# A change to a kernel

A Trainium2 kernel in raw Bass for eight cores. Each change is traced through the code before it is run; then its result is given, and at the end why.

## The inputs

The reference program's inputs, by name, type and shape, before any split over the cores:

~~~text
x: float32 [2, 512, 1024]
ctx_4096: float32 [2, 1024, 1024]
L0_attn_Wq: float32 [1024, 1024]
L0_attn_Wk: float32 [1024, 1024]
L0_attn_Wv: float32 [1024, 1024]
L0_attn_Wo: float32 [1024, 1024]
L0_xattn_x1_scale: float32 [1]
L0_xattn_x1_zp: float32 [1]
L0_xattn_x2_scale: float32 [1]
L0_xattn_x2_zp: float32 [1]
L0_ffn_gate_w: float32 [2752, 1024]
L0_ffn_up_w: float32 [2752, 1024]
L0_ffn_down_w: float32 [1024, 2752]
L0_ffn_gate_a: float32 [16, 1024]
L0_ffn_gate_b: float32 [2752, 16]
L0_ffn_up_a: float32 [16, 1024]
L0_ffn_up_b: float32 [2752, 16]
L0_ffn_down_a: float32 [16, 2752]
L0_ffn_down_b: float32 [1024, 16]
~~~

## The kernel

This version passes the check below. Parts that the changes do not touch are left out, as marked.

~~~python
import numpy as np
import concourse.bass as bass
from concourse import mybir
F32 = mybir.dt.float32
F32R = mybir.dt.float32r
BF16 = mybir.dt.bfloat16
FP16 = mybir.dt.float16
ALU = mybir.AluOpType
ACT = mybir.ActivationFunctionType
AX = mybir.AxisListType
NCORES = 8
P = 128
BATCH, SEQ, D = 2, 512, 1024
NK = D // P
KC = SEQ // P
NH, HD = 32, 32
HG = P // HD
NG = NH // HG
HALF = 512
HH = HALF // HD
FH = 2752
NM = (FH + P - 1) // P
RANK = 16
R3 = 96
EPS = 1e-5
SM_SCALE = np.float32(1.0) / np.sqrt(np.float32(HD))
P_SCALE = 8192.0
ROUND = float(1.5 * 2 ** 23)
QMID, QMAX = 128.0, 255.0
KCH = 4
NB = (FH + HALF - 1) // HALF
LASTW = FH - (NB - 1) * HALF
DW = D + RANK
DCOL = ((0, 346, 346), (346, 348, 348), (694, 346, 330))
LAST_BANKS = (2, 0, 1)
TURN_T2, FIRST_LORA = 9, 3
SLOT = 2 * DW
PROJ = [(kind, h, i) for kind, h in (("v", 0), ("q", 0), ("v", 1), ("q", 1), ("k", 0), ("k", 1)) for i in range(2)]
K0 = 8
O0 = len(PROJ)
NATT = O0 + 4
def _ffn_chunks():
# ... lines 43 to 60 left out
FFN, GATE, UP, DOWN = _ffn_chunks()
NCH = NATT + len(FFN)
NW = 5
BASE_RAW = 5
EXT_RAW = 8
LOW = ["G" if c < 2 or O0 <= c < NATT else "V" for c in range(NCH)]
RAW_CYCLE = ["e4", "b1", "e0", "e1", "e2", "e3", "b2", "b3", "e5", "e6", "e7", "b4", "b0"]
def raw_slot(c):
    return f"b{c % BASE_RAW}" if c < NATT else RAW_CYCLE[(c - NATT) % len(RAW_CYCLE)]
RAW_USERS = {}
for _c in range(NCH):
    RAW_USERS.setdefault(raw_slot(_c), []).append(_c)
def low_count(c):
    return sum(e == LOW[c] for e in LOW[:c + 1])
QUARTERS = 4
SCORE_LAG, TURN_LAG, AV_LAG = 7, 9, 10
SUM_LAG, NORM_LAG = 14, 15
HIGH_SLOT = {O0 - 1: 2, O0: 16, O0 + 1: 20, O0 + 2: 24, O0 + 3: 28, O0 + 4: 36, O0 + 5: 40}
OUT_SLOT = [32, 33, 34, 35, 38, 39, 42, 45]
RESIDUAL_SLOT = [36, 37]
KEY_SLOTS = QUARTERS * NG
NSLOT = OUT_SLOT[-1] + 1
WARM = (140, 20, 65)
def at_slot(i, lag):
    n = (i - lag) // HG
    return n if (i - lag) % HG == 0 and 0 <= n < NG else None
def scored(i):
    first = i - SCORE_LAG
    return (first, first + 1) if first % 2 == 0 and 0 <= first < NH else ()
def loaded_count(c):
    users = RAW_USERS[raw_slot(c)]
    return sum(32 if K0 <= n < O0 else 16 for n in users[:users.index(c) + 1])
UNITS = [(0, 0), (0, 1), (1, 0), (1, 1), (0, 2), (0, 3), (1, 2), (1, 3)]
UNITS += [(c, t) for c in range(2, NCH) if not K0 <= c < O0 for t in range(KC if c in (4, 5) else 1)]
def used_count(c, t=None):
    return max(i for i, unit in enumerate(UNITS) if unit[0] == c and t in (None, unit[1])) + 1
def project_count(kind, h, t):
    return used_count(PROJ.index((kind, h, 1)), t)
def wait(eng, sem, count):
    if count > 0:
        eng.wait_ge(sem, count)
class Memory:
    def __init__(self, nc, start):
        self.nc, self.top = nc, start
    def new(self, name, shape, dt):
        size = int(np.prod(shape[1:])) * (2 if dt in (BF16, FP16) else 4)
        at = self.top
        self.top += -(-size // 32) * 32
        return self.nc.alloc_sbuf_tensor_at(name, shape, dt, offset=at), at
    def over(self, at, name, shape, dt):
        return self.nc.alloc_sbuf_tensor_at(name, shape, dt, offset=at)
def build_program(nc):
    x_in = nc.dram_tensor("x", (KC, P, D), F32, kind="ExternalInput").ap()
    ctx_in = nc.dram_tensor("ctx", (NK, P, D), F32, kind="ExternalInput").ap()
    tab_in = nc.dram_tensor("tab", (P, P + 2 * HD + 2 * KC * HD), F32, kind="ExternalInput").ap()
    quant_in = nc.dram_tensor("quant", (4,), F32, kind="ExternalInput").ap()
    watt = nc.dram_tensor("watt", (NATT, P, KCH, HALF), F32, kind="ExternalInput").ap()
    wgu = nc.dram_tensor("wgu", (2 * 2 * (NB - 1), P, KCH, HALF), F32, kind="ExternalInput").ap()
    wgl = nc.dram_tensor("wgl", (2, P, KCH, 2 * LASTW), F32, kind="ExternalInput").ap()
    wdown = nc.dram_tensor("wdown", (NM, P, DW), F32, kind="ExternalInput").ap()
    gu_a = nc.dram_tensor("gu_a", (P, NK, R3), F32, kind="ExternalInput").ap()
    gu_b = nc.dram_tensor("gu_b", (R3, 2, FH), F32, kind="ExternalInput").ap()
    down_b = nc.dram_tensor("down_b", (R3, D), F32, kind="ExternalInput").ap()
    out = nc.dram_tensor("out", (P, D), F32, kind="ExternalOutput").ap()
    mem = Memory(nc, 1152)
    xT_hi, at_region = mem.new("xT_hi", [P, NK, SEQ], F32R)
    xT_lo, _ = mem.new("xT_lo", [P, NK, SEQ], F32R)
# ... lines 128 to 130 left out
    kT_hi, _ = mem.new("kT_hi", [P, 2, SEQ], F32R)
    kT_lo, _ = mem.new("kT_lo", [P, 2, SEQ], F32R)
    vp[1], at_v1 = mem.new("vp1", [P, KC, HH, 3 * HD], BF16)
    NCR = 3
# ... lines 135 to 140 left out
    for i in range(BASE_RAW):
        one, at = mem.new(f"base_raw{i}", [P, SLOT], F32)
        base_raw.append(one)
        base_lo.append(mem.over(at, f"base_lo{i}", [P, SLOT], F32R))
    w_hi, _ = mem.new("w_hi", [P, NW, SLOT], F32R)
    q2, at_q2 = mem.new("q2", [P, NK, D], BF16)
    gb_st = [mem.over(at_q2 + 8 * HALF * i, f"gb_st{i}", [R3, 2, HALF], F32R) for i in range(2)]
# ... lines 148 to 153 left out
    NPT = 3
    pT_hi, at_pT = mem.new("pT_hi", [P, NPT, KC * P], FP16)
    pT_lo, _ = mem.new("pT_lo", [P, NPT, KC * P], FP16)
    NPROB = 3
    prob, _ = mem.new("prob", [P, NPROB, SEQ], F32)
    c_raw = [mem.over(at_pT + 4 * D * i, f"c_raw{i}", [P, D], F32) for i in range(NCR)]
    assert 4 * D * NCR <= 4 * NPT * KC * P + 4 * NPROB * SEQ
    xtile = [mem.over(at_v1 + 4 * D * t if t < 3 else at_keys, f"xtile{t}", [P, D], F32) for t in range(KC)]
    assert 4 * D * 3 <= 2 * KC * HH * 3 * HD and 4 * D <= 8 * SEQ
    a_raw = mem.over(at_pT, "a_raw", [P, NK, R3], F32)
# ... lines 164 to 168 left out
    gb_raw = [mem.over(at_rope + 8 * HALF * i, f"gb_raw{i}", [R3, 2, HALF], F32) for i in range(2)]
    xres, _ = mem.new("xres", [P, D], F32)
    attn, at_attn = mem.new("attn", [P, D], F32)
    xn = mem.over(at_attn, "xn", [P, D], F32)
# ... lines 173 to 177 left out
    NHT = HALF // P
    hT_hi = mem.over(at_aT, "hT_hi", [P, 2, NHT, P], F32R)
    hT_lo = mem.over(at_aT_lo, "hT_lo", [P, 2, NHT, P], F32R)
    colsum, _ = mem.new("colsum", [P, D], F32)
# ... lines 182 to 184 left out
    tab, _ = mem.new("tab_sb", [P, P + 2 * HD + 2 * KC * HD], F32)
    ident_b, _ = mem.new("ident_b", [P, P], BF16)
    ones, _ = mem.new("ones", [P, P], BF16)
    t2, _ = mem.new("t2", [P, R3], F32)
    t2_st, _ = mem.new("t2_st", [R3, P], F32R)
    scal, _ = mem.new("scal", [P, 13], F32)
    stats, _ = mem.new("stats", [P, KC + 2, 2, 6], F32)
    mv, _ = mem.new("mv", [P, KC + 2, 2], F32)
    var, _ = mem.new("var", [P, KC + 2], F32)
    dev, _ = mem.new("dev", [P, KC + 2], F32)
    rstd, _ = mem.new("rstd", [P, KC + 2], F32)
    newt, _ = mem.new("newt", [P, KC + 2], F32)
    neg_max, _ = mem.new("neg_max", [P, NH], F32)
    sums, _ = mem.new("sums", [P, NH], F32)
    rinv, _ = mem.new("rinv", [P, NH], F32)
    warm, _ = mem.new("warm", [P, 2], F32)
    eps, _ = mem.new("eps", [P, 1], F32)
    unround, _ = mem.new("unround", [P, 1], F32)
    shift, _ = mem.new("shift", [P, KC + 2], F32)
    ident = tab[:, 0:P]
    cos_q, sin_q = tab[:, P:P + HD], tab[:, P + HD:P + 2 * HD]
    cos_sin_k = tab[:, P + 2 * HD:].rearrange("p (s t d) -> p s t d", s=2, d=HD)
    swap = [(d + HD // 2) % HD for d in range(HD)]
    S1, Z1, S2, Z2, R1, R2, D1, D2, S12, S12D1, KDD, CSC, CBI = (scal[:, i:i + 1] for i in range(13))
    bank = [nc.alloc_psum_tensor(f"bank{i}", [P, HALF], F32) for i in range(8)]
    def raw(c):
        s = raw_slot(c)
        return (base_raw if s[0] == "b" else ext_raw)[int(s[1:])]
    def low(c):
        s = raw_slot(c)
        return (base_lo if s[0] == "b" else ext_lo)[int(s[1:])]
    def high_count(c):
        return (w_hi_made, c) if c else (first_hi_made, 1)
    def chunk_done(c):
        return (keys_made, 2 * (c - K0) + 2) if K0 <= c < O0 else (used, used_count(c))
    def width(c):
        if c < NATT:
            return KCH * HALF
        kind, b, _ = FFN[c - NATT]
        return {"g": KCH * HALF, "u": KCH * HALF, "gu": KCH * 2 * LASTW}.get(kind, 2 * DW)
    def chunk_source(c):
        if c < NATT:
            return watt[c]
        kind, b, i = FFN[c - NATT]
        if kind in "gu" and kind != "gu":
            return wgu[4 * b + 2 * (kind == "u") + i]
        return wgl[i] if kind == "gu" else None
    sem = nc.alloc_semaphore
    x_loaded = [[sem(f"x_loaded{t}_{h}") for h in range(2)] for t in range(KC)]
    tab_loaded, quant_loaded = sem("tab_loaded"), sem("quant_loaded")
    c_loaded = [sem(f"c_loaded{i}") for i in range(NCR)]
    raw_loaded = {s: sem(f"raw_loaded_{s}") for s in RAW_USERS}
    a_loaded, db_loaded = sem("a_loaded"), sem("db_loaded")
    gb_loaded = [sem(f"gb_loaded{i}") for i in range(2)]
    stored = sem("stored")
    first_hi_made, w_hi_made, used = sem("first_hi_made"), sem("w_hi_made"), sem("used")
    low_made = {"V": sem("low_made_vector"), "G": sem("low_made_pool")}
    dve_seq, const_made, eps_made, scal_made = (sem(n) for n in ("dve_seq", "const_made", "eps_made", "scal_made"))
    ln_var, ln_dev, ln_rstd = sem("ln_var"), sem("ln_dev"), sem("ln_rstd")
    ln_x = [sem("ln_x_by_vector"), sem("ln_x_by_scalar")]
    x_turned, x_hi_made, x_lo_made = sem("x_turned"), sem("x_hi_made"), sem("x_lo_made")
    rope_ab, rope_c = sem("rope_ab"), sem("rope_c")
    angles_made, angles_turned, rope_k_made, keys_made, k_swapped, k_sin, k_cos, k_sum, k_hi, k_lo = (sem(n) for n in (
        "angles_made", "angles_turned", "rope_k_made", "keys_made", "k_swapped", "k_sin", "k_cos", "k_sum", "k_hi", "k_lo"))
    rope_turned, rope_hi, rope_lo = sem("rope_turned"), sem("rope_hi"), sem("rope_lo")
    v1_made, v_rest, v2_made, v3_made = (sem(n) for n in ("v1_made", "v_rest", "v2_made", "v3_made"))
    c_scaled, c_rounded, c_coded = sem("c_scaled"), sem("c_rounded"), sem("c_coded")
    score_done, max_made, exp_done = sem("score_done"), sem("max_made"), sem("exp_done")
    p_turned, p_hi_made, p_lo_made, av_done = (sem(n) for n in ("p_turned", "p_hi_made", "p_lo_made", "av_done"))
# ... lines 254 to 266 left out
    X_BANK = [(6, 7), (4, 5)]
    Q_BANK = [4, 7]
    S_BANK = [4, 5]
    O_BANK = 7
    Y_BANK = [0, 1]
    P_BANK = [6, 2]
    A_BANK = 3
    C_BANK = [2, 3]
    D_BANK = [5, 6, 7]
    L_BANK = [5, 6, 0]
    H_BANK = 4
    def p_bank(i):
        return P_BANK[i % 2]
    def gate_bank(b):
        return 2 * (b % 2)
    def up_bank(b):
        return 2 * (b % 2) + (b < NB - 1)
    def block_width(b):
        return HALF if b < NB - 1 else LASTW
    block = nc.Block()
    with block:
        @block.sync
        def _(sp):
            def load_chunk(c):
                s = raw_slot(c)
                n = RAW_USERS[s].index(c)
                if n > 0:
                    sp.wait_ge(*chunk_done(RAW_USERS[s][n - 1]))
                elif s[0] == "e":
                    i = int(s[1:])
                    if i <= 3:
                        sp.wait_ge(keys_made, NG)
                    if i in (3, 4):
                        sp.wait_ge(av_done, HH)
                    elif i == 5:
                        sp.wait_ge(score_done, NH)
                        sp.wait_ge(av_done, HH)
                    elif i > 5:
                        sp.wait_ge(av_done, NH)
                src = chunk_source(c)
                if K0 <= c < O0:
                    pair = c - K0
                    at = slice(2 * P * (pair % 2), 2 * P * (pair % 2 + 1))
                    for i in range(2):
                        sp.dma_start(raw(c)[:, 8 * P * i:8 * P * (i + 1)].rearrange("p (k c) -> p k c", k=KCH),
                                     watt[K0 + 2 * (pair // 2) + i][:, :, at]).then_inc(raw_loaded[s], 16)
                elif src is not None:
                    sp.dma_start(raw(c)[:, 0:width(c)], src.rearrange("p k c -> p (k c)")).then_inc(raw_loaded[s], 16)
                else:
                    _, b, i = FFN[c - NATT]
                    m = NHT * b + 2 * i
                    sp.dma_start(raw(c)[:, :].rearrange("p (m c) -> p m c", m=2),
                                 wdown[m:m + 2].rearrange("m p c -> p m c")).then_inc(raw_loaded[s], 16)
            def load_context(i):
                wait(sp, c_coded, i - NCR + 1)
                sp.dma_start(c_raw[i % NCR][:, :], ctx_in[i]).then_inc(c_loaded[i % NCR], 16)
            def load_gu_b(b):
                n = block_width(b)
                if b < 2:
                    sp.wait_ge(rope_turned, 2)
                else:
                    sp.wait_ge(gb_lo, b - 1)
                sp.dma_start(gb_raw[b % 2][:, :, 0:n], gu_b[:, :, b * HALF:b * HALF + n]).then_inc(gb_loaded[b % 2], 16)
            for t in range(KC):
                for h in range(2):
                    cols = slice(h * HALF, (h + 1) * HALF)
                    sp.dma_start((xtile[t] if t else xres)[:, cols], x_in[t][:, cols]).then_inc(x_loaded[t][h], 16)
                if t == 1:
                    sp.dma_start(tab[:, :], tab_in).then_inc(tab_loaded, 16)
                    load_chunk(0)
                    load_chunk(1)
            load_chunk(2)
            sp.dma_start(scal[:, 0:4], quant_in.partition_broadcast(P)).then_inc(quant_loaded, 16)
            load_chunk(3)
            for i in range(NCR):
                load_context(i)
            for c in range(4, 9):
                load_chunk(c)
            load_context(NCR)
# ... lines 346 to 351 left out
            load_gu_b(1)
            after_attention = NATT + RAW_CYCLE.index("e6")
            for c in range(NATT, NCH):
                if c == after_attention:
                    sp.wait_ge(av_done, NH)
                    sp.dma_start(a_raw[:, :, :], gu_a).then_inc(a_loaded, 16)
                if c == NATT + len(RAW_CYCLE):
                    sp.wait_ge(prod_done, 2)
                    sp.dma_start(db_raw[:, :], down_b).then_inc(db_loaded, 16)
                for b in range(2, NB):
                    if c == min(GATE[b] - 8 + len(RAW_CYCLE), NCH - 1):
                        load_gu_b(b)
                load_chunk(c)
            for i, j in enumerate(LAST_BANKS):
                at, _, n = DCOL[j]
                sp.wait_ge(y_done, i + 1)
                sp.dma_start(out[:, at:at + n], xres[:, at:at + n]).then_inc(stored, 16)
            sp.wait_ge(stored, 16 * len(DCOL))
        @block.tensor
        def _(pe):
            def weights_hi(c):
                pe.wait_ge(*high_count(c))
            def weights_lo(c):
                pe.wait_ge(low_made[LOW[c]], low_count(c))
            def weights(c, n):
                return (w_hi[:, c % NW, 0:KCH * n].rearrange("p (k c) -> p k c", k=KCH),
                        low(c)[:, 0:KCH * n].rearrange("p (k c) -> p k c", k=KCH))
            def product(c, dst, s_hi, s_lo, n, start, stop, parts=(0, 1, 2)):
                hi, lo = weights(c, n)
                for part in parts:
                    s, w = ((s_hi, hi), (s_lo, hi), (s_hi, lo))[part]
                    if part == 2:
                        weights_lo(c)
                    for k in range(KCH):
                        last = pe.matmul(dst, s(k), w[:, k, :], start=(start and part == 0 and k == 0),
                                         stop=(stop and part == 2 and k == KCH - 1))
                return last
            def project(c, t, parts=(0, 1, 2)):
                kind, h, i = PROJ[c]
                dst = bank[Q_BANK[h] if kind == "q" else t][:, :]
                last = product(c, dst, lambda k: xT_hi[:, KCH * i + k, t * P:(t + 1) * P],
                               lambda k: xT_lo[:, KCH * i + k, t * P:(t + 1) * P], HALF, i == 0, i == 1, parts)
                if 2 in parts:
                    last.then_inc(used, 1)
            def turn_x(t):
                for h in range(2):
                    pe.wait_ge(ln_x[t % 2], 2 * (t // 2) + h + 1)
                    wait(pe, x_lo_made, 2 * (t - 2) + h + 1 if t >= 2 else 0)
                    for k in range(KCH):
                        last = pe.transpose(bank[X_BANK[t % 2][h]][:, k * P:(k + 1) * P],
                                            xtile[t][:, (KCH * h + k) * P:(KCH * h + k + 1) * P], ident)
                    last.then_inc(x_turned, 1)
            def project_keys(g, quarter):
                c = K0 + g // 2
                if quarter == 0:
                    weights_hi(c)
                    if g < 2:
                        pe.wait_ge(v_rest, KC + g + 1)
                    else:
                        pe.wait_ge(k_lo, g - 1)
                hi, lo = (w.rearrange("p (k c) -> p k c", k=NK)
                          for w in (w_hi[:, c % NW, 0:KCH * HALF], low(c)[:, 0:KCH * HALF]))
                steps = [(w, x, k) for w, x in ((hi, xT_hi), (hi, xT_lo), (lo, xT_hi)) for k in range(NK)]
                n = len(steps) // QUARTERS
# ... lines 416 to 423 left out
            def turn_angles():
                pe.wait_ge(angles_made, 2)
                for i in range(2):
                    for t in range(KC):
                        last = pe.transpose(bank[5 + i][:, t * P:(t + 1) * P],
                                            angles[:, i, t, :, :].rearrange("p j d -> p (j d)"), ident)
                    last.then_inc(angles_turned, 1)
            def turn_rope(h):
                pe.wait_ge(rope_c, h + 1)
                for g in range(HALF // P):
                    last = pe.transpose(bank[Q_BANK[h]][:, g * P:(g + 1) * P],
                                        rope[:, h, 0, g * P:(g + 1) * P], ident)
                last.then_inc(rope_turned, 1)
            def score(pair):
# ... lines 438 to 442 left out
                for n, (q, k) in enumerate(((qT_hi, kT_hi), (qT_hi, kT_lo), (qT_lo, kT_hi))):
                    for i in pair:
                        rows = slice(HD * (i % HG), HD * (i % HG + 1))
                        last = pe.matmul(bank[S_BANK[i % 2]][:, :], q[rows, g, :], k[rows, g % 2, :],
                                         start=(n == 0), stop=(n == 2))
                        if n == 2:
                            last.then_inc(score_done, 1)
            def turn_prob(i):
                pe.wait_ge(exp_done, i + 1)
                wait(pe, p_lo_made, i - 1)
                if i == 1:
                    pe.wait_ge(v_rest, 2 * KC)
                for c in range(KC):
                    last = pe.transpose(bank[p_bank(i)][:, c * P:(c + 1) * P],
                                        prob[:, i % NPROB, c * P:(c + 1) * P], ident)
                last.then_inc(p_turned, 1)
            def attend(i):
# ... lines 460 to 467 left out
                for c in range(KC):
                    high = (pT_hi, 3 * HD)
                    low = (pT_lo, 2 * HD)
                    for part, n in ((high, low) if c == 0 else (low, high)):
                        last = pe.matmul(dst[:, 0:n], part[:, i % NPT, c * P:(c + 1) * P], vp[i // HH][:, c, i % HH, 0:n],
                                         start=(c == 0 and n == 3 * HD), stop=(c == KC - 1 and n == 3 * HD))
                last.then_inc(av_done, 1)
            def turn_attn(g):
                pe.wait_ge(o_normed, g + 1)
                if g == 0:
                    pe.wait_ge(v_rest, 2 * KC)
                wait(pe, a_lo_made, g)
                pe.transpose(bank[A_BANK][:, 0:P], attn[:, g * P:(g + 1) * P], ident).then_inc(a_turned, 1)
            def output_product(g):
# ... lines 482 to 484 left out
                for h in range(2):
                    c, k = O0 + 2 * (g // KCH) + h, g % KCH
                    if k == 0:
                        weights_hi(c)
                        weights_lo(c)
                    hi, lo = weights(c, HALF)
                    for part, (a, w) in enumerate(((aT_hi, hi), (aT_lo, hi), (aT_hi, lo))):
                        last = pe.matmul(bank[Y_BANK[h]][:, :], a[:, g, :], w[:, k, :], start=(g == 0 and part == 0),
                                         stop=(g == NG - 1 and part == 2))
                    if k == KCH - 1:
                        last.then_inc(used, 1)
            def add_residual(h):
                pe.wait_ge(x_loaded[0][h], 16)
                pe.matmul(bank[Y_BANK[h]][:, :], ident, xres[:, h * HALF:(h + 1) * HALF], start=False, stop=False)
            def column_sums(h, part):
                for k in range(KCH * part, KCH * (part + 1)):
                    last = pe.matmul(bank[S_BANK[h]][:, :], ones[:, :], q2[:, k, h * HALF:(h + 1) * HALF],
                                     start=(k == 0), stop=(k == NK - 1))
                if part == 1:
                    last.then_inc(col_done, 1)
            def keep_warm(n, idle_bank):
                for _ in range(n):
                    pe.matmul(bank[idle_bank][:, 0:P], ones[:, :], ones[:, :], start=True, stop=True)
            pe.wait_ge(const_made, 1)
            keep_warm(WARM[0], 0)
            pe.wait_ge(tab_loaded, 16)
            turn_x(0)
            slot = 0
            turn_x(1)
            for pair in ((0, 1), (2, 3)):
                for c in range(2):
                    for t in pair:
                        pe.wait_ge(x_hi_made, 2 * t + PROJ[c][2] + 1)
                        weights_hi(c)
                        project(c, t, (0,))
                        pe.wait_ge(x_lo_made, 2 * t + PROJ[c][2] + 1)
                        project(c, t, (1,))
                for c in range(2):
                    for t in pair:
                        project(c, t, (2,))
                    if pair[0] == 0:
                        turn_x(2 + c)
            for c in range(2, K0):
                weights_hi(c)
                if PROJ[c][0] == "q":
                    project(c, 0)
# ... lines 531 to 540 left out
            for i in range(NSLOT):
# ... lines 542 to 553 left out
                if i in RESIDUAL_SLOT:
                    add_residual(RESIDUAL_SLOT.index(i))
                if i in OUT_SLOT:
                    output_product(OUT_SLOT.index(i))
                if i == OUT_SLOT[-2] + 1:
                    pe.wait_ge(c_coded, NK)
# ... lines 560 to 563 left out
            column_sums(1, 1)
            keep_warm(WARM[1], 2)
            for h in range(2):
                pe.wait_ge(coded, h + 1)
# ... lines 568 to 571 left out
            for h in range(2):
# ... lines 573 to 582 left out
                last.then_inc(prod_done, 1)
            keep_warm(WARM[2], 7)
            for h in range(2):
                pe.wait_ge(ln_x[0], KC + h + 1)
# ... lines 587 to 590 left out
            def lora_inputs():
                pe.wait_ge(ga_lo, 1)
                pe.wait_ge(x3_lo_made, 2)
                for n, (a, xT) in enumerate(((a_hi, x3T_hi), (a_hi, x3T_lo), (a_lo, x3T_hi))):
                    for k in range(NK):
                        last = pe.matmul(bank[6][0:R3, 0:P], a[:, k, :], xT[:, k, :],
                                         start=(n == 0 and k == 0), stop=(n == 2 and k == NK - 1))
                last.then_inc(t_done, 1)
            def gate_or_up(b, first, dst, n, parts):
                for i in range(2):
                    c = first + i
                    weights_hi(c)
                    for part in range(3):
                        if first == GATE[0] and part < 2:
                            pe.wait_ge((x3_hi_made, x3_lo_made)[part], i + 1)
                        last = product(c, dst[:, 0:n], lambda k: x3T_hi[:, KCH * i + k, :],
                                       lambda k: x3T_lo[:, KCH * i + k, :], n, i == 0, False, (part,))
                    if i == 0:
                        last.then_inc(used, 1)
# ... lines 610 to 621 left out
            def turn_hidden(b):
                pe.wait_ge(hid_made, b + 1)
                wait(pe, h_lo_made, b)
                n = block_width(b)
                for m in range(-(-n // P)):
                    rows = min(P, n - m * P)
                    last = pe.transpose(bank[H_BANK][0:rows, m * P:(m + 1) * P], hid[:, m * P:m * P + rows], ident)
                last.then_inc(h_turned, 1)
            def turn_t2():
                pe.wait_ge(t2_made, 1)
                pe.transpose(bank[H_BANK][0:R3, 0:P], t2[:, :], ident).then_inc(t2_turned, 1)
            def lora_term(j):
                at, _, n = DCOL[j]
                pe.matmul(bank[L_BANK[j]][:, 0:n], t2_st[:, :], db_st[:, at:at + n],
                          start=(j == 2), stop=True).then_inc(lora_done, 1)
# ... lines 637 to 681 left out
        def _(act):
            def split_high(c):
                s = raw_slot(c)
                act.wait_ge(raw_loaded[s], loaded_count(c))
                if c >= NW:
                    act.wait_ge(*chunk_done(c - NW))
                nc.scalar.activation(w_hi[:, c % NW, 0:width(c)], raw(c)[:, 0:width(c)], ACT.Copy).then_inc(w_hi_made, 1)
            def split_quarter(c, j):
                s = raw_slot(c)
                n = width(c) // 4
                if j == 0:
                    act.wait_ge(raw_loaded[s], loaded_count(c))
                    act.wait_ge(*chunk_done(c - NW))
                last = nc.scalar.activation(w_hi[:, c % NW, j * n:(j + 1) * n], raw(c)[:, j * n:(j + 1) * n], ACT.Copy)
                if j == 3:
                    last.then_inc(w_hi_made, 1)
            def root(k, n, m=1):
                act.wait_ge(ln_var, k)
                nc.scalar.activation(dev[:, n:n + m], mv[:, n:n + m, 1], ACT.Sqrt, bias=eps[:, :]).then_inc(ln_dev, 1)
            def normalise(t):
                act.wait_ge(ln_rstd, t // 2 + 1)
                for h in range(2):
                    cols = slice(h * HALF, (h + 1) * HALF)
                    nc.scalar.activation(xtile[t][:, cols], xtile[t][:, cols], ACT.Identity, scale=rstd[:, t:t + 1],
                                         bias=shift[:, t:t + 1]).then_inc(ln_x[1], 1)
            def x_high(t):
                for h in range(2):
                    act.wait_ge(x_turned, 2 * t + h + 1)
                    nc.scalar.activation(xT_hi[:, KCH * h:KCH * (h + 1), t * P:(t + 1) * P],
                                         bank[X_BANK[t % 2][h]][:, :].rearrange("p (k t) -> p k t", k=KCH),
                                         ACT.Copy).then_inc(x_hi_made, 1)
            def rope_high(h):
                act.wait_ge(rope_turned, h + 1)
                nc.scalar.activation(qT_hi[:, KCH * h:KCH * (h + 1), :],
                                     bank[Q_BANK[h]][:, :].rearrange("p (g t) -> p g t", g=KCH),
                                     ACT.Copy).then_inc(rope_hi, 1)
            def keys_high(g):
                act.wait_ge(k_sum, g + 1)
                wait(act, score_done, HG * (g - 1))
                nc.scalar.activation(kT_hi[:, g % 2, :], bank[g % 2][:, :], ACT.Copy).then_inc(k_hi, 1)
            def value_first(v):
                h, t = v // KC, v % KC
                act.wait_ge(used, project_count("v", h, t))
                nc.scalar.activation(vp[h][:, t, :, 0:HD],
                                     bank[t][:, :].rearrange("p (h d) -> p h d", d=HD), ACT.Copy).then_inc(v1_made, 1)
            def context_affine(i):
                act.wait_ge(c_loaded[i % NCR], 16 * (i // NCR + 1))
                nc.scalar.activation(c_raw[i % NCR][:, :], c_raw[i % NCR][:, :], ACT.Relu,
                                     scale=R2, bias=Z2).then_inc(c_scaled, 1)
            def context_code(i):
                act.wait_ge(c_rounded, i + 1)
                nc.scalar.activation(q2[:, i, :], c_raw[i % NCR][:, :], ACT.Identity, bias=unround[:, :]).then_inc(c_coded, 1)
            def exponent(i):
                act.wait_ge(max_made, i + 1)
                wait(act, p_turned, i - NPROB + 1)
                nc.scalar.activation(prob[:, i % NPROB, :], bank[S_BANK[i % 2]][:, :], ACT.Exp, bias=neg_max[:, i:i + 1],
                                     accum_out=sums[:, i:i + 1]).then_inc(exp_done, 1)
            def prob_high(i):
                act.wait_ge(p_turned, i + 1)
                wait(act, av_done, i - NPT + 1)
                nc.scalar.activation(pT_hi[:, i % NPT, :], bank[p_bank(i)][:, :], ACT.Copy,
                                     scale=P_SCALE).then_inc(p_hi_made, 1)
            def attn_high(g):
                act.wait_ge(a_turned, g + 1)
                nc.scalar.activation(aT_hi[:, g, :], bank[A_BANK][:, 0:P], ACT.Copy).then_inc(a_hi_made, 1)
# ... lines 747 to 816 left out
            cols = slice(HALF, D)
            nc.scalar.activation(xn[:, cols], bank[Y_BANK[1]][:, :], ACT.Identity, scale=CSC, bias=CBI).then_inc(code_scaled, 1)
            act.wait_ge(code_turned, 1)
            nc.scalar.activation(q1T[:, 0:KCH, :], bank[6][:, :].bitcast(BF16)[:, 0:HALF].rearrange("p (k t) -> p k t", k=KCH),
# ... lines 821 to 824 left out
            def lora_high(b):
                n = block_width(b)
                act.wait_ge(gb_loaded[b % 2], 16 * (b // 2 + 1))
                if b < 2:
                    act.wait_ge(prod_done, 2)
                else:
                    act.wait_ge(used, used_count(UP[b - 2] + 1))
                nc.scalar.activation(gb_st[b % 2][:, :, 0:n], gb_raw[b % 2][:, :, 0:n], ACT.Copy).then_inc(gb_hi, 1)
# ... lines 833 to 843 left out
            def silu(b):
                act.wait_ge(used, used_count(GATE[b] + 1))
                wait(act, hid_made, b)
                n = block_width(b)
                nc.scalar.activation(sil[:, 0:n], bank[gate_bank(b)][:, 0:n], ACT.Silu).then_inc(sil_made, 1)
            def hidden_high(b):
                act.wait_ge(h_turned, b + 1)
                if b >= 2:
                    act.wait_ge(used, used_count(DOWN[b - 2] + 1))
                n = block_width(b)
                for m in range(0, n, HALF if n == HALF else P):
                    rows, cols = min(P, n - m), HALF if n == HALF else P
                    last = nc.scalar.activation(hT_hi[0:rows, b % 2, :, :].rearrange("p m t -> p (m t)")[:, m:m + cols],
                                                bank[H_BANK][0:rows, m:m + cols], ACT.Copy)
                last.then_inc(h_hi_made, 1)
# ... lines 859 to 881 left out
            def split_low(c):
                if LOW[c] == "G":
                    pool.wait_ge(*high_count(c))
                    n = width(c)
                    nc.gpsimd.tensor_tensor(low(c)[:, 0:n], raw(c)[:, 0:n], w_hi[:, c % NW, 0:n].bitcast(F32),
                                            ALU.subtract).then_inc(low_made["G"], 1)
            def keys_sine(g):
                pool.wait_ge(k_swapped, g + 1)
                if g == 0:
                    pool.wait_ge(rope_k_made, 2)
                nc.gpsimd.tensor_tensor(k_rot[:, g % 2, :], k_rot[:, g % 2, :], rope_k[:, 1, :], ALU.mult).then_inc(k_sin, 1)
            def value_third(v):
                h, t = v // KC, v % KC
                pool.wait_ge(v2_made, v + 1)
                nc.gpsimd.tensor_tensor(vp[h][:, t, :, 2 * HD:3 * HD],
                                        rope[:, v % 4 // 2, v % 2, :].rearrange("p (h d) -> p h d", d=HD),
                                        vp[h][:, t, :, HD:2 * HD], ALU.subtract).then_inc(v3_made, 1)
# ... lines 899 to 907 left out
        def _(dve):
            links = [0]
            def link(ins):
                links[0] += 1
                ins.then_inc(dve_seq, 1)
                dve.wait_ge(dve_seq, links[0])
            def split_low(c):
                if LOW[c] == "V":
                    dve.wait_ge(*high_count(c))
                    n = width(c)
                    nc.vector.tensor_tensor(low(c)[:, 0:n], raw(c)[:, 0:n], w_hi[:, c % NW, 0:n].bitcast(F32),
                                            ALU.subtract).then_inc(low_made["V"], 1)
            def norm_stats(n, src, h):
                return nc.vector.bn_stats(stats[:, n, h, :], src[:, h * HALF:(h + 1) * HALF])
            def norm_root(k, n, m=1):
# ... lines 923 to 938 left out
            def norm_scale(n, m=1):
                return nc.vector.tensor_tensor(rstd[:, n:n + m], rstd[:, n:n + m], newt[:, n:n + m], ALU.mult)
            def normalise(n, dst, src):
                for h in range(2):
                    cols = slice(h * HALF, (h + 1) * HALF)
                    nc.vector.tensor_scalar(dst[:, cols], src[:, cols], mv[:, n, 0:1], rstd[:, n:n + 1],
                                            ALU.subtract, ALU.mult).then_inc(ln_x[0], 1)
            def x_low(t):
                for h in range(2):
                    dve.wait_ge(x_hi_made, 2 * t + h + 1)
                    dst = (slice(None), slice(KCH * h, KCH * (h + 1)), slice(t * P, (t + 1) * P))
                    nc.vector.tensor_tensor(xT_lo[dst], bank[X_BANK[t % 2][h]][:, :].rearrange("p (k t) -> p k t", k=KCH),
                                            xT_hi[dst].bitcast(F32), ALU.subtract).then_inc(x_lo_made, 1)
            def rope_products(h):
# ... lines 953 to 959 left out
                for to, frm in ((0, half), (half, 0)):
                    last = nc.vector.tensor_tensor(b[:, :, to:to + half], src[:, :, frm:frm + half],
                                                   sin_q[:, to:to + half].unsqueeze(1).broadcast_to([P, HH, half]), ALU.mult)
                last.then_inc(rope_ab, 1)
                dve.wait_ge(rope_ab, h + 1)
                nc.vector.tensor_tensor(rope[:, h, 0, :], rope[:, h, 0, :], rope[:, h, 1, :], ALU.add).then_inc(rope_c, 1)
            def rope_low(h):
                dve.wait_ge(rope_hi, h + 1)
                at = slice(KCH * h, KCH * (h + 1))
                nc.vector.tensor_tensor(qT_lo[:, at, :], bank[Q_BANK[h]][:, :].rearrange("p (g t) -> p g t", g=KCH),
                                        qT_hi[:, at, :].bitcast(F32), ALU.subtract).then_inc(rope_lo, 1)
            def keys_swap(g):
                dve.wait_ge(keys_made, g + 1)
                if g == 0:
                    dve.wait_ge(rope_k_made, 2)
                nc.vector.stream_shuffle(k_rot[:, g % 2, :], bank[g % 2][:, :], swap).then_inc(k_swapped, 1)
                dve.wait_ge(k_swapped, g + 1)
                nc.vector.tensor_tensor(bank[g % 2][:, :], bank[g % 2][:, :], rope_k[:, 0, :], ALU.mult).then_inc(k_cos, 1)
            def keys_sum(g):
                dve.wait_ge(k_sin, g + 1)
                dve.wait_ge(k_cos, g + 1)
                nc.vector.tensor_tensor(bank[g % 2][:, :], bank[g % 2][:, :], k_rot[:, g % 2, :], ALU.add).then_inc(k_sum, 1)
            def keys_low(g):
                dve.wait_ge(k_hi, g + 1)
                nc.vector.tensor_tensor(kT_lo[:, g % 2, :], bank[g % 2][:, :], kT_hi[:, g % 2, :].bitcast(F32),
                                        ALU.subtract).then_inc(k_lo, 1)
            def value_parts(v):
                h, t = v // KC, v % KC
                rest = rope[:, v % 4 // 2, v % 2, :].rearrange("p (h d) -> p h d", d=HD)
                dve.wait_ge(v1_made, v + 1)
                wait(dve, v3_made, v - 3)
                if v == KC:
                    dve.wait_ge(rope_turned, 1)
                nc.vector.tensor_tensor(rest, bank[t][:, :].rearrange("p (h d) -> p h d", d=HD), vp[h][:, t, :, 0:HD],
                                        ALU.subtract).then_inc(v_rest, 1)
                dve.wait_ge(v_rest, v + 1)
                nc.vector.tensor_copy(vp[h][:, t, :, HD:2 * HD], rest).then_inc(v2_made, 1)
            def context_round(i):
                dve.wait_ge(c_scaled, i + 1)
                nc.vector.tensor_scalar(c_raw[i % NCR][:, :], c_raw[i % NCR][:, :], QMAX, ROUND,
                                        ALU.min, ALU.add).then_inc(c_rounded, 1)
            def maximum(i):
                dve.wait_ge(score_done, i + 1)
                nc.vector.tensor_reduce(neg_max[:, i:i + 1], bank[S_BANK[i % 2]][:, :], AX.X, ALU.max,
                                        negate=True).then_inc(max_made, 1)
            def prob_low(i):
                dve.wait_ge(p_hi_made, i + 1)
                nc.vector.scalar_tensor_tensor(out=pT_lo[:, i % NPT, :], in0=bank[p_bank(i)][:, :], scalar=P_SCALE,
                                               in1=pT_hi[:, i % NPT, :], op0=ALU.mult, op1=ALU.subtract).then_inc(p_lo_made, 1)
            def attn_sums(g):
                dve.wait_ge(av_done, HG * (g + 1))
                nc.vector.tensor_reduce(attn[:, g * P:(g + 1) * P].rearrange("p (j d) -> p j d", d=HD),
                                        bank[O_BANK][:, 0:3 * P].rearrange("p (j c d) -> p j d c", c=3, d=HD),
                                        AX.X, ALU.add).then_inc(o_summed, 1)
            def attn_norm(g):
                heads = slice(HG * g, HG * (g + 1))
                dve.wait_ge(o_summed, g + 1)
                dve.wait_ge(rinv_made, g + 1)
                dst = attn[:, g * P:(g + 1) * P].rearrange("p (j d) -> p j d", d=HD)
                nc.vector.scalar_tensor_tensor(out=dst, in0=dst, scalar=1.0 / P_SCALE,
                                               in1=rinv[:, heads].unsqueeze(2).broadcast_to([P, HG, HD]),
                                               op0=ALU.mult, op1=ALU.mult).then_inc(o_normed, 1)
            def attention_slot(i):
# ... lines 1023 to 1025 left out
                if group is not None:
                    heads = slice(HG * group, HG * (group + 1))
                    nc.vector.reciprocal(rinv[:, heads], sums[:, heads]).then_inc(rinv_made, 1)
                    attn_sums(group)
# ... lines 1030 to 1039 left out
                if at_slot(i, QUARTERS) is not None:
                    keys_sum(at_slot(i, QUARTERS))
            def attn_low(g):
                dve.wait_ge(a_hi_made, g + 1)
                nc.vector.tensor_tensor(aT_lo[:, g, :], bank[A_BANK][:, 0:P], aT_hi[:, g, :].bitcast(F32),
                                        ALU.subtract).then_inc(a_lo_made, 1)
            nc.vector.memset(warm[:, :], 1.0)
            nc.vector.memset(ones[:, :], 1.0).then_inc(const_made, 1)
            nc.vector.memset(unround[:, :], -(ROUND + QMID))
            nc.vector.memset(eps[:, :], EPS).then_inc(eps_made, 1)
            nc.vector.memset(t2[:, :], 0.0)
            def load_stats(t):
                for h in range(2):
                    dve.wait_ge(x_loaded[t][h], 16)
                    last = norm_stats(t, xtile[t] if t else xres, h)
                link(last)
            def tile_scales(t):
                norm_root(t // 2 + 1, t, 2)
                link(norm_scale(t, 2))
                nc.vector.tensor_tensor(shift[:, t + 1:t + 2], shift[:, t + 1:t + 2], rstd[:, t + 1:t + 2], ALU.mult).then_inc(ln_rstd, 1)
                normalise(t, xtile[t], xtile[t] if t else xres)
            load_stats(0)
            load_stats(1)
            tile_scales(0)
            dve.wait_ge(raw_loaded[raw_slot(0)], 16)
            nc.vector.tensor_copy(w_hi[:, 0, 0:width(0)], raw(0)[:, 0:width(0)]).then_inc(first_hi_made, 1)
            x_low(0)
            x_low(1)
            load_stats(2)
            load_stats(3)
            tile_scales(2)
            split_low(0)
            x_low(2)
            x_low(3)
            dve.wait_ge(quant_loaded, 16)
            nc.vector.reciprocal(R1, S1)
            nc.vector.tensor_tensor(S12, S1, S2, ALU.mult)
            nc.vector.tensor_scalar(D1, Z1, -1.0, QMID, ALU.mult, ALU.add)
# ... lines 1078 to 1119 left out
            for h in range(2):
                dve.wait_ge(used, used_count(O0 + 2 + h))
                ins = nc.vector.bn_stats(stats[:, n2, h, :], bank[Y_BANK[h]][:, :])
            link(ins)
# ... lines 1124 to 1128 left out
            for h in range(2):
                cols = slice(h * HALF, (h + 1) * HALF)
                if h == 0:
                    dve.wait_ge(code_affine, 1)
                    link(nc.vector.tensor_scalar(xn[:, cols], bank[Y_BANK[0]][:, :], CSC, CBI, ALU.mult, ALU.add))
                else:
                    dve.wait_ge(code_scaled, 1)
                link(nc.vector.tensor_scalar(xn[:, cols], xn[:, cols], 0.0, QMAX, ALU.max, ALU.min))
                nc.vector.tensor_scalar(code[:, cols], xn[:, cols], ROUND, ROUND + QMID,
                                        ALU.add, ALU.subtract).then_inc(coded, 1)
            for h in range(2):
                cols = slice(h * HALF, (h + 1) * HALF)
                dve.wait_ge(col_made, h + 1)
                if h == 1:
                    dve.wait_ge(code_turned, 2)
                    nc.vector.tensor_copy(q1T[:, KCH:NK, :],
                                          bank[7][:, :].bitcast(BF16)[:, 0:HALF].rearrange("p (k t) -> p k t", k=KCH)
                                          ).then_inc(q1_out[1], 1)
                ins = nc.vector.scalar_tensor_tensor(out=xres[:, cols], in0=colsum[:, cols], scalar=S12D1, in1=bank[Y_BANK[h]][:, :],
                                                     op0=ALU.mult, op1=ALU.add)
            link(ins)
            split_low(NATT + 2)
            for h in range(2):
                cols = slice(h * HALF, (h + 1) * HALF)
                dve.wait_ge(prod_done, h + 1)
                link(nc.vector.scalar_tensor_tensor(out=xres[:, cols], in0=bank[C_BANK[h]][:, :], scalar=S12, in1=xres[:, cols],
                                                    op0=ALU.mult, op1=ALU.add))
                ins = norm_stats(n3, xres, h)
            link(ins)
            norm_root(4, n3)
# ... lines 1159 to 1171 left out
            def lora_low(b):
                n = block_width(b)
                dve.wait_ge(gb_hi, b + 1)
                rows = slice(0, 32)
                nc.vector.tensor_tensor(gb_st[b % 2][rows, :, 0:n], gb_raw[b % 2][rows, :, 0:n],
                                        gb_st[b % 2][rows, :, 0:n].bitcast(F32), ALU.subtract).then_inc(gb_lo, 1)
# ... lines 1178 to 1187 left out
            def hidden(b):
                dve.wait_ge(sil_made, b + 1)
                dve.wait_ge(used, used_count(UP[b] + 1))
                wait(dve, h_turned, b)
                n = block_width(b)
                at = 0 if b < NB - 1 else n
                nc.vector.tensor_tensor(hid[:, 0:n], sil[:, 0:n], bank[up_bank(b)][:, at:at + n], ALU.mult).then_inc(hid_made, 1)
            def hidden_low(b):
                dve.wait_ge(h_hi_made, b + 1)
                n = block_width(b)
                for m in range(0, n, HALF if n == HALF else P):
                    rows, cols = min(P, n - m), HALF if n == HALF else P
                    hi = hT_hi[0:rows, b % 2, :, :].rearrange("p m t -> p (m t)")[:, m:m + cols]
                    lo = hT_lo[0:rows, b % 2, :, :].rearrange("p m t -> p (m t)")[:, m:m + cols]
                    last = nc.vector.tensor_tensor(lo, bank[H_BANK][0:rows, m:m + cols], hi.bitcast(F32), ALU.subtract)
                last.then_inc(h_lo_made, 1)
# ... lines 1204 to 1220 left out
            at, _, n = DCOL[2]
            nc.vector.tensor_tensor(xres[:, at:at + n], xres[:, at:at + n], bank[D_BANK[2]][:, 0:n], ALU.add).then_inc(y_added, 1)
            dve.wait_ge(t2_hi, 1)
            nc.vector.tensor_tensor(t2_st[64:R3, :], bank[H_BANK][64:R3, 0:P], t2_st[64:R3, :].bitcast(F32), ALU.subtract).then_inc(t2_lo, 1)
            dve.wait_ge(y_added, 1)
            for i, j in enumerate(LAST_BANKS):
                at, _, n = DCOL[j]
                dve.wait_ge(lora_done, i + 1)
                nc.vector.tensor_tensor(xres[:, at:at + n], xres[:, at:at + n], bank[L_BANK[j]][:, 0:n], ALU.add).then_inc(y_done, 1)
def _arrange(inputs):
    a = {k: np.asarray(v) for k, v in inputs.items()}
    def halves(w):
        w = w.reshape(2, KCH, P, 2, HALF).transpose(3, 0, 2, 1, 4)
        return w.reshape(4, P, KCH, HALF)
# ... lines 1235 to 1238 left out
    def blocks(w):
        wt = w.T.reshape(2, KCH, P, FH).transpose(0, 2, 1, 3)
        full = wt[..., :(NB - 1) * HALF].reshape(2, P, KCH, NB - 1, HALF).transpose(3, 0, 1, 2, 4)
        return full, wt[..., (NB - 1) * HALF:]
# ... lines 1243 to 1250 left out
    def three(w, at):
        z = np.zeros((3, 32, w.shape[1]), w.dtype)
        z[:, at:at + RANK] = w
        return z.reshape(R3, -1)
# ... lines 1255 to 1272 left out
def kernel(**inputs):
    import concourse.bacc as bacc
    from concourse.bass_utils import run_bass_kernel_spmd
    nc = bacc.Bacc("TRN2", target_bir_lowering=False, num_devices=NCORES, dynamic_dma_scratch_size=1024)
    build_program(nc)
    r = run_bass_kernel_spmd(nc, _arrange(inputs), core_ids=list(range(NCORES)))
    tiles = np.stack([r.results[core]["out"] for core in range(NCORES)])
    return tiles.reshape(BATCH, SEQ, D)
~~~

## The check

Each version is built for the chip and then run in the instruction-level simulator with its race detector on. The run must end, and the outputs must be finite and agree with the reference within bounds. A version can fail by a data race, a semaphore race, a deadlock, NaN or inf, wrong values, a read of memory that it has not written, or a refusal by the build. The simulator fills memory that was never written with NaN and refuses most reads of bytes that still belong to an earlier tile.

## Change 1, to the kernel above

~~~diff
--- before.py
+++ after.py
@@ -80,7 +80,7 @@
 RESIDUAL_SLOT = [36, 37]
 KEY_SLOTS = QUARTERS * NG
 NSLOT = OUT_SLOT[-1] + 1
-WARM = (140, 20, 65)
+WARM = (110, 20, 65)
 def at_slot(i, lag):
     n = (i - lag) // HG
     return n if (i - lag) % HG == 0 and 0 <= n < NG else None
@@ -214,7 +214,7 @@
         s = raw_slot(c)
         return (base_lo if s[0] == "b" else ext_lo)[int(s[1:])]
     def high_count(c):
-        return (w_hi_made, c) if c else (first_hi_made, 1)
+        return (w_hi_made, c) if c else (first_hi_made, 2)
     def chunk_done(c):
         return (keys_made, 2 * (c - K0) + 2) if K0 <= c < O0 else (used, used_count(c))
     def width(c):
@@ -230,7 +230,7 @@
             return wgu[4 * b + 2 * (kind == "u") + i]
         return wgl[i] if kind == "gu" else None
     sem = nc.alloc_semaphore
-    x_loaded = [[sem(f"x_loaded{t}_{h}") for h in range(2)] for t in range(KC)]
+    x_loaded = [sem(f"x_loaded{t}") for t in range(KC)]
     tab_loaded, quant_loaded = sem("tab_loaded"), sem("quant_loaded")
     c_loaded = [sem(f"c_loaded{i}") for i in range(NCR)]
     raw_loaded = {s: sem(f"raw_loaded_{s}") for s in RAW_USERS}
@@ -238,6 +238,7 @@
     gb_loaded = [sem(f"gb_loaded{i}") for i in range(2)]
     stored = sem("stored")
     first_hi_made, w_hi_made, used = sem("first_hi_made"), sem("w_hi_made"), sem("used")
+    first_loaded = sem("first_loaded")
     low_made = {"V": sem("low_made_vector"), "G": sem("low_made_pool")}
     dve_seq, const_made, eps_made, scal_made = (sem(n) for n in ("dve_seq", "const_made", "eps_made", "scal_made"))
     ln_var, ln_dev, ln_rstd = sem("ln_var"), sem("ln_dev"), sem("ln_rstd")
@@ -304,7 +305,11 @@
                     elif i > 5:
                         sp.wait_ge(av_done, NH)
                 src = chunk_source(c)
-                if K0 <= c < O0:
+                if c == 0:
+                    for i in range(2):
+                        at = slice(KCH * HALF // 2 * i, KCH * HALF // 2 * (i + 1))
+                        sp.dma_start(raw(c)[:, at], src.rearrange("p k c -> p (k c)")[:, at]).then_inc((first_loaded, raw_loaded[s])[i], 16)
+                elif K0 <= c < O0:
                     pair = c - K0
                     at = slice(2 * P * (pair % 2), 2 * P * (pair % 2 + 1))
                     for i in range(2):
@@ -328,9 +333,7 @@
                     sp.wait_ge(gb_lo, b - 1)
                 sp.dma_start(gb_raw[b % 2][:, :, 0:n], gu_b[:, :, b * HALF:b * HALF + n]).then_inc(gb_loaded[b % 2], 16)
             for t in range(KC):
-                for h in range(2):
-                    cols = slice(h * HALF, (h + 1) * HALF)
-                    sp.dma_start((xtile[t] if t else xres)[:, cols], x_in[t][:, cols]).then_inc(x_loaded[t][h], 16)
+                sp.dma_start((xtile[t] if t else xres)[:, :], x_in[t]).then_inc(x_loaded[t], 16)
                 if t == 1:
                     sp.dma_start(tab[:, :], tab_in).then_inc(tab_loaded, 16)
                     load_chunk(0)
@@ -383,6 +386,8 @@
                     if part == 2:
                         weights_lo(c)
                     for k in range(KCH):
+                        if (c, part, k) == (0, 0, KCH // 2):
+                            weights_hi(c)
                         last = pe.matmul(dst, s(k), w[:, k, :], start=(start and part == 0 and k == 0),
                                          stop=(stop and part == 2 and k == KCH - 1))
                 return last
@@ -494,7 +499,7 @@
                     if k == KCH - 1:
                         last.then_inc(used, 1)
             def add_residual(h):
-                pe.wait_ge(x_loaded[0][h], 16)
+                pe.wait_ge(x_loaded[0], 16)
                 pe.matmul(bank[Y_BANK[h]][:, :], ident, xres[:, h * HALF:(h + 1) * HALF], start=False, stop=False)
             def column_sums(h, part):
                 for k in range(KCH * part, KCH * (part + 1)):
@@ -515,7 +520,10 @@
                 for c in range(2):
                     for t in pair:
                         pe.wait_ge(x_hi_made, 2 * t + PROJ[c][2] + 1)
-                        weights_hi(c)
+                        if c == 0:
+                            pe.wait_ge(first_hi_made, 1)
+                        else:
+                            weights_hi(c)
                         project(c, t, (0,))
                         pe.wait_ge(x_lo_made, 2 * t + PROJ[c][2] + 1)
                         project(c, t, (1,))
@@ -1049,8 +1057,8 @@
             nc.vector.memset(eps[:, :], EPS).then_inc(eps_made, 1)
             nc.vector.memset(t2[:, :], 0.0)
             def load_stats(t):
+                dve.wait_ge(x_loaded[t], 16)
                 for h in range(2):
-                    dve.wait_ge(x_loaded[t][h], 16)
                     last = norm_stats(t, xtile[t] if t else xres, h)
                 link(last)
             def tile_scales(t):
@@ -1061,8 +1069,10 @@
             load_stats(0)
             load_stats(1)
             tile_scales(0)
-            dve.wait_ge(raw_loaded[raw_slot(0)], 16)
-            nc.vector.tensor_copy(w_hi[:, 0, 0:width(0)], raw(0)[:, 0:width(0)]).then_inc(first_hi_made, 1)
+            for i in range(2):
+                at = slice(width(0) // 2 * i, width(0) // 2 * (i + 1))
+                dve.wait_ge((first_loaded, raw_loaded[raw_slot(0)])[i], 16)
+                nc.vector.tensor_copy(w_hi[:, 0, at], raw(0)[:, at]).then_inc(first_hi_made, 1)
             x_low(0)
             x_low(1)
             load_stats(2)
~~~

### Trace

1. The diff in order.
 - `WARM[0]` goes from 140 to 110: PE filler matmuls into bank 0.
 - `high_count(0)` becomes `(first_hi_made, 2)`.
 - `x_loaded` becomes four semaphores instead of eight, and `first_loaded` is new.
 - `load_chunk(0)` becomes two DMAs into `base_raw[0]`, signalling `first_loaded` and `raw_loaded["b0"]`.
 - The x load becomes one full-width DMA per tile.
 - `product` gains a `weights_hi(0)` at `(c, part, k) == (0, 0, 2)`.
 - `add_residual` waits on `x_loaded[0]`.
 - The first projection loop waits on `first_hi_made >= 1` for chunk 0.
 - `load_stats` waits once per tile.
 - The DVE copy into `w_hi[:, 0, ...]` becomes two half copies.

2. `WARM[0]`. `keep_warm(WARM[0], 0)` runs 110 matmuls with `start=True, stop=True` into columns 0 to 127 of bank 0. They read only `ones`, after `const_made`. Bank 0 is next written by `project(0, 0, (0,))`, on the same engine, whose first matmul has `start=True`. The Trainium skill's TensorE page says matmuls start and complete in program order, so the number of fillers changes time only.

3. x loads. Each tile has one `sp.dma_start((xtile[t] if t else xres)[:, :], x_in[t])`, shapes [128, 1024] on both sides, and one increment of 16. Are all printed waits still full counts? `load_stats(t)` waits for 16, and so does `add_residual`. For t = 0, `xres` is complete before either `bn_stats`. For t = 3, `xtile[3]` lies over the keys region and is complete before its stats. Both halves are covered by one DMA, so 16 means all 1024 columns landed. The `normalise` functions read `xtile` after stats, the scalar one through `ln_rstd`, which DVE raises after `link(last)`. No printed line still indexes `x_loaded[t][h]` after the diff; whether an omitted line does cannot be seen.

4. Could the merged semaphore be met by a different increment? Each `x_loaded[t]` receives exactly one DMA in the printed code and has the single threshold 16. Closed. Semaphores in total fall by eight and rise by five, so that budget shrinks.

5. Chunk 0 load. `raw_slot(0)` is `b0`, n = 0 and s starts with "b", so no wait precedes it. `KCH * HALF` = 2048, so the slices are 0:1024 and 1024:2048 of `raw(0)`, and the same columns of `src.rearrange("p k c -> p (k c)")`. Together they cover `width(0)` = 2048, within SLOT = 2080. The first half adds 16 to `first_loaded`, the second adds 16 to `raw_loaded["b0"]`.

6. Does the count for later users of b0 hold? `RAW_USERS["b0"]` begins 0, 5, 10. `loaded_count(5)` sums 16 + 16 = 32, with chunk 0 contributing 16. The second half supplies exactly that 16; putting both halves there would have given 32 too early. So chunk 5's wait for 32 is met only when its own DMA has landed. Chunk 10 is a key chunk and adds 32, giving 64, and that branch is untouched.

7. Can chunk 5's DMA overwrite b0 while the first half is still landing or being read? It waits `chunk_done(0)` = `(used, used_count(0))`. The last unit of chunk 0 is (0, 3), at index 5, so the threshold is 6. `used` rises only from projections containing part 2, after `weights_lo(0)`, which needs Pool's `split_low(0)`, which needs `first_hi_made >= 2`. Both DVE copies are then finished, and each followed its own half's DMA. The order is complete for both halves.

8. DVE copies. Trip i = 0: `at` = 0:1024, wait `first_loaded >= 16`, copy `raw(0)` to `w_hi[:, 0, 0:1024]`, `first_hi_made` becomes 1. Trip i = 1: 1024:2048, wait `raw_loaded["b0"] >= 16`, `first_hi_made` becomes 2. The operands are fp32 in SBUF and an F32R tile in SBUF, the same types as the former single copy. Two increments come from one engine; the Trainium skill's PSUM page calls the VectorE queue strict FIFO, so value 1 means the first copy. The loop variable `at` in the DVE body is reassigned before its later use (`at, _, n = DCOL[2]`), and the nested functions that use `at` define their own.

9. PE reads. For pair (0, 1), c = 0, t = 0: wait `x_hi_made >= 1`, then `first_hi_made >= 1`. In `product`, `w[:, k, :]` for k = 0 and 1 spans columns 0:512 and 512:1024, exactly the first copy. Before k = 2 the condition `(0, 0, 2)` holds, so `weights_hi(0)` waits for 2; k = 2 and 3 then read 1024:2048. The boundary `KCH // 2` matches `width(0) // 2`. For t = 1, and for pair (2, 3), the `first_hi_made` waits are already met. `project(0, t, (1,))` comes after part 0 on the same queue, so all of the high part is covered; part 2 reads `low(0)` behind `weights_lo`.

10. Does the wait inside the accumulation group disturb it? It sits between k = 1 and k = 2 of bank t, on PE itself. No other matmul is issued into that bank in between, and the start flag stays on k = 0 only. The bits in PSUM remain set, so k = 2 adds.

11. Other users of `high_count(0)`. `LOW[0]` is "G", so Pool's `split_low(0)` waits for 2 before overwriting `raw(0)`, which shares bytes with `low(0)`. With the old value 1, Pool could have overwritten the second half under DVE's copy; the hunk to 2 shuts this off. DVE's own `split_low(0)` does nothing, because `LOW[0]` is not "V". ACT refills `w_hi` slot 0 for chunk 5 only after `chunk_done(0)`, later than both copies and all chunk 0 matmuls.

12. Is there a cycle? SP issues x0, x1, tab, both chunk 0 halves and chunk 1 with no wait. DVE reaches the copies after `tile_scales(0)`, whose inputs are x0, x1 and ACT's root; neither copy needs PE. PE, held at k = 2, needs only the second copy. DVE's `x_low(0)` follows the copies and needs `x_turned`, which PE raised before projecting, and ACT's `x_high`. Every chain ends in an unconditional DMA.

13. Weighing. The riskiest new access is PE reading `w_hi[:, 0, 1024:2048]` after only `first_hi_made >= 1`; it is closed by `if (c, part, k) == (0, 0, KCH // 2): weights_hi(c)` with the threshold 2. Pool's overwrite is closed by the same threshold, and the b0 count stays 16. The remaining doubt is an unseen user of `x_loaded`. The forecast is that the version will pass.

Verdict before the run: it passes the check (chance of passing: 95 in 100).

### Result

The version passed the check. It also gave the right result on a Trainium2 chip.

## Why change 1 passed

A near version failed with a semaphore race:

~~~text
SemaphoreRace: DVE (I-3360) waits for semaphore $109 raw_loaded_b0 >= 16, which can be met by SP (I-148) (incremented it to 16) and also by SP (I-149) (incremented it to 32): on hardware the wait may pass after either.
~~~

From that version to this one:

~~~diff
--- before.py
+++ after.py
@@ -90,5 +90,5 @@
 def loaded_count(c):
     users = RAW_USERS[raw_slot(c)]
-    return sum(32 if K0 <= n < O0 or n == 0 else 16 for n in users[:users.index(c) + 1])
+    return sum(32 if K0 <= n < O0 else 16 for n in users[:users.index(c) + 1])
 UNITS = [(0, 0), (0, 1), (1, 0), (1, 1), (0, 2), (0, 3), (1, 2), (1, 3)]
 UNITS += [(c, t) for c in range(2, NCH) if not K0 <= c < O0 for t in range(KC if c in (4, 5) else 1)]
@@ -239,4 +239,5 @@
     stored = sem("stored")
     first_hi_made, w_hi_made, used = sem("first_hi_made"), sem("w_hi_made"), sem("used")
+    first_loaded = sem("first_loaded")
     low_made = {"V": sem("low_made_vector"), "G": sem("low_made_pool")}
     dve_seq, const_made, eps_made, scal_made = (sem(n) for n in ("dve_seq", "const_made", "eps_made", "scal_made"))
@@ -308,5 +309,5 @@
                     for i in range(2):
                         at = slice(KCH * HALF // 2 * i, KCH * HALF // 2 * (i + 1))
-                        sp.dma_start(raw(c)[:, at], src.rearrange("p k c -> p (k c)")[:, at]).then_inc(raw_loaded[s], 16)
+                        sp.dma_start(raw(c)[:, at], src.rearrange("p k c -> p (k c)")[:, at]).then_inc((first_loaded, raw_loaded[s])[i], 16)
                 elif K0 <= c < O0:
                     pair = c - K0
@@ -1071,5 +1072,5 @@
             for i in range(2):
                 at = slice(width(0) // 2 * i, width(0) // 2 * (i + 1))
-                dve.wait_ge(raw_loaded[raw_slot(0)], 16 * (i + 1))
+                dve.wait_ge((first_loaded, raw_loaded[raw_slot(0)])[i], 16)
                 nc.vector.tensor_copy(w_hi[:, 0, at], raw(0)[:, at]).then_inc(first_hi_made, 1)
             x_low(0)
~~~

The change could most easily have broken where chunk 0 is split into two DMAs in flight together. The DVE copies each half as it lands, so its first wait must stand for the first half alone. The line that keeps it right is `.then_inc((first_loaded, raw_loaded[s])[i], 16)`, matched by `dve.wait_ge((first_loaded, raw_loaded[raw_slot(0)])[i], 16)`: before the first copy, `first_loaded` receives only the first DMA's 16, and `raw_loaded_b0` only the second's.

The near version put both halves on `raw_loaded[s]` and waited for `16 * (i + 1)`. Its message names that wait at 16, met by SP I-148 or by SP I-149. They are the two half loads: they raise the semaphore to 16 and to 32, and its next user, chunk 5, would raise it further. The rule comes from the message and from the Trainium skill's DMA page: a DMA's up to 16 engines finish independently, so with two DMAs on one semaphore a count of 16 can mix increments of both, and the first half may not be complete. The near version on a chip: not run.

With one 16 left on `raw_loaded_b0`, `loaded_count(5)` is 16 + 16 = 32 and needs no `n == 0` term. Readers are held as well: PE waits for `first_hi_made` 1 before k = 0 and 2 before k = 2, and Pool waits for 2.

The trace in hindsight. The forecast was right. Steps 5 to 8 decided it: separate semaphores, one full count per half, and each copy behind its own wait. Step 6 considered sharing only for chunk 5's wait at 32; the shared semaphore's first failure was the DVE wait at 16, which the trace did not test. Step 7 is false in "`used` rises only from projections containing part 2": `output_product` and `gate_or_up` also increment it. The conclusion stands, since the first six increments are chunks 0 and 1 in the order of `UNITS`. Step 3 is inexact in saying that the `normalise` functions read `xtile`: for t = 0 the DVE one reads `xres`, which also follows that tile's stats. Step 12 rested partly on left-out lines, ACT's order and `norm_root`; the result settles that, and step 3's doubt about an unseen `x_loaded[t][h]`.

To carry over. When one load is split into two DMAs whose parts are consumed as they land, check that each part's wait sits on a semaphore that the other DMA, unless the wait counts it too, raises only after that wait or after the increments the wait counts, and recount the slot's cumulative load count.
